# Bounding the outstanding indirect scatters of the routed rows into `hs` on the GpSimd queue

A Trainium2 kernel in raw Bass, reviewed for correctness before it was run.

## The reference

~~~python
import numpy as np
import jax
import jax.numpy as jnp
def _softmax(x, axis=-1):
    return jax.nn.softmax(x, axis=axis)
def _gelu(x):
    return jax.nn.gelu(x, approximate=True)
def _silu(x):
    return jax.nn.silu(x)
def _sigmoid(x):
    return jax.nn.sigmoid(x)
def _layernorm(x, axis=-1, eps=1e-05):
    m = jnp.mean(x, axis=axis, keepdims=True)
    v = jnp.var(x, axis=axis, keepdims=True)
    return (x - m) / jnp.sqrt(v + eps)
def _scatter_add(tgt, idx, src, axis=0):
    return tgt.at[idx].add(src)
def _segment_sum(src, seg, n):
    return jax.ops.segment_sum(src, seg, n)
kernel_name = 'mk_decoder_preln_d1_seqx_r4_a85ea0'
def setup_inputs(seed: int=0):
    np.random.seed(seed)
    _w = jnp.asarray
    def _rec_inputs():
        import jax
        import jax.numpy as jnp
        _rk = jax.random.key(seed)
        x = -0.0002928 + 1 * jax.random.normal(jax.random.fold_in(_rk, 1), (16, 128, 256), jnp.float32)
        _lenS = 128 - jax.random.randint(jax.random.fold_in(_rk, 7), (16,), 0, max(1, 128 // 4) + 1, jnp.int32)
        _lenS2 = 128 - jax.random.randint(jax.random.fold_in(_rk, 8), (16,), 0, max(1, 128 // 4) + 1, jnp.int32)
        _ctx_1024P = jax.random.normal(jax.random.fold_in(_rk, 11), (16, 16, 256), jnp.float32)
        _ctx_1024c = jax.random.dirichlet(jax.random.fold_in(_rk, 511), 0.3 * jnp.ones((16,), jnp.float32), (16, 128))
        _ctx_1024t = jnp.einsum('bsk,bkd->bsd', _ctx_1024c, _ctx_1024P)
        _ctx_1024t = _ctx_1024t * jax.lax.rsqrt(jnp.mean(jnp.square(_ctx_1024t)) + 1e-12) * 0.953939
        ctx_1024 = 4.13588e-05 + 0.999923 * (_ctx_1024t + 0.3 * jax.random.normal(jax.random.fold_in(_rk, 611), (16, 128, 256), jnp.float32))
        return (x, ctx_1024)
    x, ctx_1024 = _rec_inputs()
    def _L0_attn_setup():
        import jax, jax.numpy as jnp
        import numpy as np
        HEADS = 16
        HEAD_DIM = 64
        EMB = 256
        B, S = (4, 512)
        SCALE = 1.0 / 8.0
        MASK_PENALTY = -50.0
        key = jax.random.key(seed)
        ks = jax.random.split(key, 5)
        x = jax.random.normal(ks[0], (B, S, EMB), dtype=jnp.float32)
        Wq = jax.random.normal(ks[1], (EMB, HEADS * HEAD_DIM), dtype=jnp.float32) * 0.02
        Wk = jax.random.normal(ks[2], (EMB, HEADS * HEAD_DIM), dtype=jnp.float32) * 0.02
        Wv = jax.random.normal(ks[3], (EMB, HEADS * HEAD_DIM), dtype=jnp.float32) * 0.02
        Wr = jax.random.normal(ks[4], (HEADS * HEAD_DIM, EMB), dtype=jnp.float32) * 0.02
        return {'x': x, 'Wq': Wq, 'Wk': Wk, 'Wv': Wv, 'Wr': Wr}
    _L0_attn_all = _L0_attn_setup()
    _L0_attn_in = {k: v for k, v in _L0_attn_all.items() if k in ('Wq', 'Wk', 'Wv', 'Wr')}
    del _L0_attn_all
    def _L0_xattn_setup():
        import jax, jax.numpy as jnp
        import numpy as np
        HIDDEN = 256
        HEADS = 16
        HEAD_DIM = 64
        key = jax.random.key(seed)
        ks = jax.random.split(key, 7)
        B, Q, K = (2, 512, 1024)
        s = 1.0 / np.sqrt(HIDDEN)
        return {'query': jax.random.normal(ks[0], (B, Q, HIDDEN), dtype=jnp.float32), 'key': jax.random.normal(ks[1], (B, K, HIDDEN), dtype=jnp.float32), 'value': jax.random.normal(ks[2], (B, K, HIDDEN), dtype=jnp.float32), 'w_q': jax.random.normal(ks[3], (HIDDEN, HEADS * HEAD_DIM), dtype=jnp.float32) * s, 'w_k': jax.random.normal(ks[4], (HIDDEN, HEADS * HEAD_DIM), dtype=jnp.float32) * s, 'w_v': jax.random.normal(ks[5], (HIDDEN, HEADS * HEAD_DIM), dtype=jnp.float32) * s, 'w_o': jax.random.normal(ks[6], (HEADS * HEAD_DIM, HIDDEN), dtype=jnp.float32) * s}
    _L0_xattn_all = _L0_xattn_setup()
    _L0_xattn_in = {k: v for k, v in _L0_xattn_all.items() if k in ('w_q', 'w_k', 'w_v', 'w_o')}
    del _L0_xattn_all
    def _L0_ffn_setup():
        import jax, jax.numpy as jnp
        import numpy as np
        MODEL_DIM = 256
        HIDDEN = 512
        NUM_GROUPS = 2
        EXPERTS_PER_GP = 4
        NUM_EXPERTS = NUM_GROUPS * EXPERTS_PER_GP
        TOP_K = 2
        B, T = (2, 512)
        def _swiglu(x):
            a, b = jnp.split(x, 2, axis=-1)
            return jax.nn.silu(a) * b
        key = jax.random.key(seed)
        ks = jax.random.split(key, 7)
        s = 0.02
        return {'x': jax.random.normal(ks[0], (B, T, MODEL_DIM), jnp.float32), 'w_in': jax.random.normal(ks[1], (HIDDEN * 2, MODEL_DIM), jnp.float32) * s, 'w_out': jax.random.normal(ks[2], (MODEL_DIM, HIDDEN), jnp.float32) * s, 'w1': jax.random.normal(ks[3], (HIDDEN * 2, MODEL_DIM), jnp.float32) * s, 'w2': jax.random.normal(ks[4], (NUM_EXPERTS, MODEL_DIM, HIDDEN), jnp.float32) * s, 'wg': jax.random.normal(ks[5], (NUM_GROUPS, MODEL_DIM), jnp.float32) * s, 'we': jax.random.normal(ks[6], (NUM_EXPERTS, MODEL_DIM), jnp.float32) * s, 'gb': jnp.zeros((NUM_GROUPS,), jnp.float32), 'eb': jnp.zeros((NUM_EXPERTS,), jnp.float32)}
    _L0_ffn_all = _L0_ffn_setup()
    _L0_ffn_in = {k: v for k, v in _L0_ffn_all.items() if k in ('w_in', 'w_out', 'w1', 'w2', 'wg', 'we', 'gb', 'eb')}
    del _L0_ffn_all
    return {'x': x, 'ctx_1024': ctx_1024, 'L0_attn_Wq': _L0_attn_in['Wq'], 'L0_attn_Wk': _L0_attn_in['Wk'], 'L0_attn_Wv': _L0_attn_in['Wv'], 'L0_attn_Wr': _L0_attn_in['Wr'], 'L0_xattn_w_q': _L0_xattn_in['w_q'], 'L0_xattn_w_k': _L0_xattn_in['w_k'], 'L0_xattn_w_v': _L0_xattn_in['w_v'], 'L0_xattn_w_o': _L0_xattn_in['w_o'], 'L0_ffn_w_in': _L0_ffn_in['w_in'], 'L0_ffn_w_out': _L0_ffn_in['w_out'], 'L0_ffn_w1': _L0_ffn_in['w1'], 'L0_ffn_w2': _L0_ffn_in['w2'], 'L0_ffn_wg': _L0_ffn_in['wg'], 'L0_ffn_we': _L0_ffn_in['we'], 'L0_ffn_gb': _L0_ffn_in['gb'], 'L0_ffn_eb': _L0_ffn_in['eb']}
def reference(x, ctx_1024, L0_attn_Wq, L0_attn_Wk, L0_attn_Wv, L0_attn_Wr, L0_xattn_w_q, L0_xattn_w_k, L0_xattn_w_v, L0_xattn_w_o, L0_ffn_w_in, L0_ffn_w_out, L0_ffn_w1, L0_ffn_w2, L0_ffn_wg, L0_ffn_we, L0_ffn_gb, L0_ffn_eb):
    import jax
    import jax.numpy as jnp
    def _L0_attn_ref(x, Wq, Wk, Wv, Wr):
        import jax, jax.numpy as jnp
        import numpy as np
        HEADS = 16
        HEAD_DIM = 64
        EMB = 256
        B, S = (4, 512)
        SCALE = 1.0 / 8.0
        MASK_PENALTY = -50.0
        b, s, _ = x.shape
        q = (x @ Wq).reshape(b, s, HEADS, HEAD_DIM)
        k = (x @ Wk).reshape(b, s, HEADS, HEAD_DIM)
        v = (x @ Wv).reshape(b, s, HEADS, HEAD_DIM)
        scores = SCALE * jnp.einsum('bqhd,bkhd->bhqk', q, k)
        causal = jnp.triu(jnp.ones((s, s), dtype=x.dtype), k=1)
        scores = scores + MASK_PENALTY * causal
        attn = jax.nn.softmax(scores, axis=-1)
        out = jnp.einsum('bhqk,bkhd->bqhd', attn, v).reshape(b, s, HEADS * HEAD_DIM)
        return out @ Wr
    def _L0_xattn_ref(query, key, value, w_q, w_k, w_v, w_o):
        import jax, jax.numpy as jnp
        import numpy as np
        HIDDEN = 256
        HEADS = 16
        HEAD_DIM = 64
        B, Q, _ = query.shape
        Kl = key.shape[1]
        scale = HEAD_DIM ** (-0.5)
        q = (query @ w_q).reshape(B, Q, HEADS, HEAD_DIM).transpose(0, 2, 1, 3)
        k = (key @ w_k).reshape(B, Kl, HEADS, HEAD_DIM).transpose(0, 2, 1, 3)
        v = (value @ w_v).reshape(B, Kl, HEADS, HEAD_DIM).transpose(0, 2, 1, 3)
        scores = jnp.einsum('bhqd,bhkd->bhqk', q, k) * scale
        attn = jax.nn.softmax(scores, axis=-1)
        out = jnp.einsum('bhqk,bhkd->bhqd', attn, v)
        out = out.transpose(0, 2, 1, 3).reshape(B, Q, HEADS * HEAD_DIM)
        return out @ w_o
    def _L0_ffn_ref(x, w_in, w_out, w1, w2, wg, we, gb, eb):
        import jax, jax.numpy as jnp
        import numpy as np
        MODEL_DIM = 256
        HIDDEN = 512
        NUM_GROUPS = 2
        EXPERTS_PER_GP = 4
        NUM_EXPERTS = NUM_GROUPS * EXPERTS_PER_GP
        TOP_K = 2
        B, T = (2, 512)
        def _swiglu(x):
            a, b = jnp.split(x, 2, axis=-1)
            return jax.nn.silu(a) * b
        Bs, Ts, C = x.shape
        S = Bs * Ts
        flat = x.reshape(S, C)
        shared = _swiglu(flat @ w_in.T) @ w_out.T
        g_probs = jax.nn.softmax(flat @ wg.T + gb, axis=-1)
        g_idx = jnp.argmax(g_probs, axis=-1)
        e_logits = flat @ we.T + eb
        egid = jnp.arange(NUM_EXPERTS) // EXPERTS_PER_GP
        masked = jnp.where(g_idx[:, None] == egid[None, :], e_logits, -jnp.inf)
        e_probs = jax.nn.softmax(masked, axis=-1)
        g_prob = jnp.take_along_axis(g_probs, g_idx[:, None], axis=1)
        p_expert = e_probs * g_prob
        topv, topi = jax.lax.top_k(p_expert, TOP_K)
        w_se = jnp.zeros((S, NUM_EXPERTS), x.dtype).at[jnp.arange(S)[:, None], topi].add(topv)
        h = _swiglu(flat @ w1.T)
        routed = jnp.zeros_like(shared)
        for e in range(NUM_EXPERTS):
            routed = routed + h * w_se[:, e:e + 1] @ w2[e].T
        return (shared + routed).reshape(Bs, Ts, C)
    x = x + _L0_attn_ref(_layernorm(x, axis=-1), L0_attn_Wq, L0_attn_Wk, L0_attn_Wv, L0_attn_Wr)
    x = x + _L0_xattn_ref(_layernorm(x, axis=-1), ctx_1024, ctx_1024, L0_xattn_w_q, L0_xattn_w_k, L0_xattn_w_v, L0_xattn_w_o)
    x = x + _L0_ffn_ref(_layernorm(x, axis=-1), L0_ffn_w_in, L0_ffn_w_out, L0_ffn_w1, L0_ffn_w2, L0_ffn_wg, L0_ffn_we, L0_ffn_gb, L0_ffn_eb)
    return x
_drawn_inputs = setup_inputs
def setup_inputs(seed=0):
    import zlib
    import numpy as np
    out = dict(_drawn_inputs(seed))
    spreads = {'L0_ffn_gb': (0.0, 0.8), 'L0_ffn_eb': (0.0, 0.8)}
    factors = {'L0_attn_Wq': 8.0,
     'L0_attn_Wk': 8.0,
     'L0_ffn_w_in': 3.303,
     'L0_ffn_w_out': 3.15,
     'L0_ffn_w1': 8.0,
     'L0_ffn_w2': 8.0,
     'L0_ffn_wg': 8.0,
     'L0_ffn_we': 8.0}
    for name, (base, spread) in spreads.items():
        noise = np.random.default_rng([zlib.crc32(name.encode()), seed]).standard_normal(out[name].shape)
        drawn = base * np.exp(spread * noise) if base else spread * noise
        out[name] = jnp.asarray(drawn.astype(out[name].dtype))
    for name, factor in factors.items():
        out[name] = (out[name] * factor).astype(out[name].dtype)
    return out
~~~

## The kernel before

This version passed the check below.

Parts that the change does not touch are left out, as marked.

~~~python
from contextlib import ExitStack
import concourse.bass as bass
from concourse import mybir
F32 = mybir.dt.float32
F32R = mybir.dt.float32r
ACT = mybir.ActivationFunctionType
ALU = mybir.AluOpType
AX = mybir.AxisListType
P = 128
B, S, D = 16, 128, 256
HEADS, HD = 16, 64
INNER = HEADS * HD
HID = 512
GROUPS, PER_GROUP = 2, 4
NE = GROUPS * PER_GROUP
NG = GROUPS + NE
TOP_K = 2
EPS = 1e-5
MASK = -50.0
SCALE = HD ** -0.5
LARGE = 3e38
TPG = 4
GT = TPG * P
NGRP = B // TPG
KT = D // P
PAIRS = HEADS // 2
HT = HID // P
CHUNK = KT * INNER
WARM = 13
STAGES = 3
CHOICES = TOP_K
NT = (CHOICES * B * S + NE * (P - 1)) // P
SLOTS = NT * P
LOADS = 6
YGS = 12
BIG = 65536.0
BUFS = 3
HSLOTS = 12
def build(nc, x, ctxT, wq, wk, wv, wr, xq, xk, xv, xr, w1, win, wout, w2, wgate, bgate, out):
    ctx = ExitStack()
    with ctx:
        def sem(name):
            return ctx.enter_context(nc.semaphore(name))
        def sb(name, shape, dt=F32, stack=ctx):
            return stack.enter_context(nc.sbuf_tensor(name, shape, dt))
        def ps(name):
            return ctx.enter_context(nc.psum_tensor(name, [P, 2, 512], F32))
        xres = sb("xres", [P, B, D])
        stage = sb("stage", [P, STAGES, CHUNK])
        ident = sb("ident", [P, P])
        mask = sb("mask", [P, P])
        z = sb("z", [P, TPG, D])
        zhi = sb("zhi", [P, KT, GT], F32R)
        zlo = sb("zlo", [P, KT, GT], F32R)
        bnst = sb("bnst", [P, TPG, 6])
        mv = sb("mv", [P, TPG, 2])
        veps = sb("veps", [P, TPG])
        rstd = sb("rstd", [P, TPG])
        mhalf = sb("mhalf", [P, TPG])
        eps = sb("eps", [P, TPG])
        psS, psW, psT, psA = ps("psS"), ps("psW"), ps("psT"), ps("psA")
        x_first = [sem(f"x_first{t}") for t in range(TPG)]
        x_in = [sem(f"x_in{g}") for g in range(1, NGRP)]
        stage_in = [sem(f"stage_in{k}") for k in range(STAGES)]
        gate_in, ctx_in = sem("gate_in"), sem("ctx_in")
        zeroed, consts, ffn_ones, ffn_consts = sem("zeroed"), sem("consts"), sem("ffn_ones"), sem("ffn_consts")
        w_hi, w_lo, w_lo_pool = sem("w_hi"), sem("w_lo"), sem("w_lo_pool")
        g_hi, g_lo = sem("g_hi"), sem("g_lo")
        c_hi, c_lo = sem("c_hi"), sem("c_lo")
        bn_done, bn_seen, mv_done, eps_done, rstd_done, z_done = (
            sem("bn_done"), sem("bn_seen"), sem("mv_done"), sem("eps_done"), sem("rstd_done"), sem("z_done"))
        rstd_seen, z_centred = sem("rstd_seen"), sem("z_centred")
        zT_mm, z_hi, z_lo = sem("zT_mm"), sem("z_hi"), sem("z_lo")
        qk_mm, q_hi, q_lo, k_hi, k_lo = sem("qk_mm"), sem("q_hi"), sem("q_lo"), sem("k_hi"), sem("k_lo")
        v_mm, v_hi, v_lo = sem("v_mm"), sem("v_hi"), sem("v_lo")
        s_seen = sem("s_seen")
        s_mm, min_done, exp_done, recip_done, prob_done = (
            sem("s_mm"), sem("min_done"), sem("exp_done"), sem("recip_done"), sem("prob_done"))
        pT_mm, pT_hi, pT_lo = sem("pT_mm"), sem("pT_hi"), sem("pT_lo")
        oT_mm, oT_hi, oT_lo = sem("oT_mm"), sem("oT_hi"), sem("oT_lo")
        proj_mm, res_done = sem("proj_mm"), sem("res_done")
        gate_mm, gate_biased, gate_T, gate_copied, gate_step, gate_exp = (
            sem("gate_mm"), sem("gate_biased"), sem("gate_T"), sem("gate_copied"), sem("gate_step"), sem("gate_exp"))
        ab_mm, silu_done, h_done, h_hi, h_lo = (
            sem("ab_mm"), sem("silu_done"), sem("h_done"), sem("h_hi"), sem("h_lo"))
        shared_mm, shared_added = sem("shared_mm"), sem("shared_added")
        slots_zero, sel_done, slot_mm, slot_step, slots_known, experts_known, weights_known = (
            sem("slots_zero"), sem("sel_done"), sem("slot_mm"), sem("slot_step"), sem("slots_known"),
            sem("experts_known"), sem("weights_known"))
        scattered = sem("scattered")
        w2_copied, w2_hi, w2_lo, unsel_done = sem("w2_copied"), sem("w2_hi"), sem("w2_lo"), sem("unsel_done")
        w2_in = [sem(f"w2_in{k}") for k in range(HT)]
        hl_in = [sem(f"hl_in{i}") for i in range(LOADS)]
        hT_mm, hT_hi, hT_lo, y_mm, y_copied = sem("hT_mm"), sem("hT_hi"), sem("hT_lo"), sem("y_mm"), sem("y_copied")
        y_out = [sem(f"y_out{i}") for i in range(BUFS)]
        yg_in = [sem(f"yg_in{i}") for i in range(YGS)]
        added, stored = sem("added"), sem("stored")
        hs = nc.dram_tensor("hs", [SLOTS, HID], F32, kind="Internal").ap()
        ys = nc.dram_tensor("ys", [SLOTS, D], F32, kind="Internal").ap()
        w2_raw = nc.dram_tensor("w2_raw", [HT, P, NE * D], F32, kind="Internal").ap()
        def flat(ap):
            return ap.rearrange("p a b -> p (a b)")
        def rows(g):
            return xres[:, bass.ds(g * TPG, TPG), :]
        def row_tile(g, t):
            return flat(xres[:, bass.ds(g * TPG + t, 1), :])
        def product(o, lhs, rhs, start, stop, **kw):
            (lh, ll), (rh, rl) = lhs, rhs
            nc.tensor.matmul(o, lh, rl, start=start, stop=False, **kw)
            nc.tensor.matmul(o, lh, rh, start=False, stop=False, **kw)
            return nc.tensor.matmul(o, ll, rh, start=False, stop=stop, **kw)
        def ln_stats(dve, g, row_g, loaded=()):
            for t in range(TPG):
                if loaded:
                    dve.wait_ge(loaded[t], 16)
                nc.vector.bn_stats(bnst[:, t, :], row_tile(row_g, t)).then_inc(bn_done, 1)
            dve.wait_ge(bn_done, (g + 1) * TPG)
            dve.sem_inc(bn_seen, 1)
            for t in range(TPG):
                nc.vector.bn_aggr(mv[:, t, :], bnst[:, t, :]).then_inc(mv_done, 1)
        def ln_rows(dve, g, row_g):
            dve.wait_ge(rstd_done, g + 1)
            if not (isinstance(g, int) and g == 0):
                dve.wait_ge(zT_mm, g * KT)
            for t in range(TPG):
                nc.vector.tensor_scalar(z[:, t, :], row_tile(row_g, t), mv[:, t, 0:1], rstd[:, t:t + 1],
                                        ALU.subtract, ALU.mult).then_inc(z_done, 1)
        def ln_scale(pool, g):
            pool.wait_ge(mv_done, (g + 1) * TPG)
            nc.gpsimd.tensor_tensor(veps[:], mv[:, :, 1], eps[:], ALU.add).then_inc(eps_done, 1)
            pool.wait_ge(eps_done, g + 1)
            nc.gpsimd.tensor_tensor(rstd[:], veps[:], mhalf[:], ALU.pow).then_inc(rstd_done, 1)
        def ln_rows_pool(pool, g, row_g, tiles):
            if 0 in tiles:
                pool.wait_ge(rstd_done, g + 1)
                pool.wait_ge(zT_mm, g * KT)
                pool.sem_inc(rstd_seen, 1)
            for t in tiles:
                nc.gpsimd.tensor_tensor(z[:, t, :], row_tile(row_g, t), mv[:, t, 0:1].broadcast_to([P, D]),
                                        ALU.subtract).then_inc(z_centred, 1)
            pool.wait_ge(z_centred, g * TPG + tiles[-1] + 1 - TPG)
            for t in tiles:
                nc.gpsimd.tensor_tensor(z[:, t, :], z[:, t, :], rstd[:, t:t + 1].broadcast_to([P, D]),
                                        ALU.mult).then_inc(z_done, 1)
        def z_transposes(pe, g, banks):
            pe.wait_ge(z_done, (g + 1) * TPG)
            for k in range(KT):
                for t in range(TPG):
                    mm = nc.tensor.transpose(banks[:, k, t * P:(t + 1) * P], z[:, t, k * P:(k + 1) * P], ident[:])
                mm.then_inc(zT_mm, 1)
        def z_split_hi(act, g, banks, hi=None):
            hi = zhi if hi is None else hi
            for k in range(KT):
                act.wait_ge(zT_mm, g * KT + k + 1)
                nc.scalar.activation(hi[:, k, :], banks[:, k, :], ACT.Copy).then_inc(z_hi, 1)
        def z_split_lo(dve, g, banks, split=None):
            hi, lo = split or (zhi, zlo)
            for k in range(KT):
                dve.wait_ge(z_hi, g * KT + k + 1)
                nc.vector.tensor_tensor(lo[:, k, :], banks[:, k, :], hi[:, k, :].bitcast(F32),
                                        ALU.subtract).then_inc(z_lo, 1)
        def residual(dve, G, sub):
            dve.wait_ge(proj_mm, (G + 1) * PAIRS)
            for i in range(2):
                half = flat(xres[:, bass.ds((G - sub * NGRP) * TPG + 2 * i, 2), :])
                r = nc.vector.tensor_tensor(half, psA[:, i, :], half, ALU.add)
            r.then_inc(res_done, 1)
        L0 = 2 * NGRP
        def gate_logits(pe, g, z_g):
            pe.wait_ge(z_lo, (g + L0 + 1) * KT)
            for k in range(KT):
                mm = product(psW[0:NG, 0, :], (gws[0][:, k, :], gws[1][:, k, :]), (z_g[0][:, k, :], z_g[1][:, k, :]),
                             k == 0, k == KT - 1)
            mm.then_inc(gate_mm, 1)
        def token_half(pair, z_g, t, half, k):
            r, c = slice(t * P, (t + 1) * P), slice(half * HID, (half + 1) * HID)
            return product(pair[:, half, :], (z_g[0][:, k, r], z_g[1][:, k, r]), (w1s[0][:, k, c], w1s[1][:, k, c]),
                           k == 0, k == KT - 1)
        w1s = [sb(f"w1_{n}", [P, KT, 2 * HID], F32R) for n in ("hi", "lo")]
        graw = sb("graw", [P, KT, NG])
        gbias = sb("gbias", [NG, 1])
        gws = [sb(f"gw_{n}", [P, KT, NG], F32R) for n in ("hi", "lo")]
        PIECES = [f"{w} {half}" for w, half in
                  (("wq", "lower"), ("wk", "lower"), ("wv", "lower"), ("wv", "upper"), ("wq", "upper"), ("wr", "lower"),
                   ("wk", "upper"), ("wr", "upper"),
                   ("xq", "lower"), ("xk", "lower"), ("xv", "lower"), ("xv", "upper"), ("xr", "lower"), ("xq", "upper"),
                   ("xk", "upper"), ("xr", "upper"), ("w1", "lower"), ("w1", "upper"))]
        PIECES += ["win", "wout"]
        BY_POOL = ("wk upper", "wr lower", "wr upper", "xv upper", "xr lower", "xk upper", "xr upper",
                   "w1 lower")
        def wait_lo(eng, name):
            before = PIECES[:PIECES.index(name) + 1]
            by_pool = sum(n in BY_POOL for n in before)
            if name in BY_POOL:
                eng.wait_ge(w_lo_pool, by_pool)
            else:
                eng.wait_ge(w_lo, len(before) - by_pool)
        def piece(n, shape):
            return stage[:, n % STAGES, 0:shape[1] * shape[2]].rearrange("p (a b) -> p a b", a=shape[1])
        def load(sp, n, src):
            if n >= STAGES:
                wait_lo(sp, PIECES[n - STAGES])
            sp.dma_start(piece(n, src.shape), src).then_inc(stage_in[n % STAGES], 16)
        def weights_hi(act, n, dst, scale=1.0):
            act.wait_ge(stage_in[n % STAGES], 16 * (n // STAGES + 1))
            nc.scalar.activation(dst, piece(n, dst.shape), ACT.Copy, scale=scale).then_inc(w_hi, 1)
        def weights_lo(dve, n, dst, hi, scale=1.0):
            dve.wait_ge(w_hi, n + 1)
# ... lines 209 to 217 left out
        H_AT = (6, 7, 8, 9, 10, 11, 0, 1, 2, 3, 4, 5)
# ... lines 219 to 221 left out
        with att:
# ... lines 223 to 241 left out
            Q, K, V = 0, 1, 2
            HC, HP = INNER // 2, PAIRS // 2
# ... lines 244 to 251 left out
            N_SELF = len(pieces)
# ... lines 253 to 255 left out
            N_ATT = len(pieces)
# ... lines 257 to 259 left out
            SWAPS = {(0, 0): ("wq upper", "wr lower"), (0, 1): ("wk upper",), (0, 2): ("wr upper",),
# ... lines 261 to 264 left out
            STEPS = 2 * NGRP * PAIRS
            PEEL = 3
            LN_AT = PEEL
            GATE_AT = (2 * NGRP - 1, 4)
            N_CONST = 4
# ... lines 270 to 666 left out
                        out_project((j - 2) % PAIRS, j % 2)
                    if j < TPG:
                        pe.wait_ge(q_lo, s + 2)
                        if j == 0:
                            wait_lo(pe, f"{'wx'[sub]}v upper")
                        v_project(sub, 1, j, 0)
                    if j == PAIRS - 2:
                        pe.wait_ge(q_lo, s + 2)
                        pe.wait_ge(k_lo, s + 2)
                        z_transposes(pe, G + 1, psW)
                    if j == PAIRS - 1 and after < 2:
                        v_first_half(after, G + 1)
                z_transposes(pe, 0, psW)
                qk_project(0, 0, 0)
                v_first_half(0, 0)
                step(0, 0, 0, 0, depth=0)
                for j in range(1, PEEL):
                    step(0, 0, j, 0, depth=min(j, 2))
                with pe.Fori(0, NGRP - 1) as G:
                    for j in range(PEEL, PAIRS):
                        step(0, G, j, 0)
                    for j in range(PEEL):
                        step(0, G + 1, j, 0)
                for j in range(PEEL, PAIRS):
                    step(0, NGRP - 1, j, 1)
                for j in range(PEEL):
                    step(1, NGRP, j, 1)
                with pe.Fori(NGRP, 2 * NGRP - 1) as G:
                    for j in range(PEEL, PAIRS):
                        step(1, G, j, 1)
                    for j in range(PEEL):
                        step(1, G + 1, j, 1)
                for j in range(PEEL, PAIRS):
                    step(1, 2 * NGRP - 1, j, 2)
                p_transposes(STEPS)
                out_project(PAIRS - 2, 0)
                wait_lo(pe, "w1 lower")
                wait_lo(pe, "w1 upper")
                pe.wait_ge(exp_done, 2 * STEPS)
                for k in range(KT):
                    token_half(psS, (zhi, zlo), 0, 0, k)
                weighted_values(STEPS, PAIRS - 1)
                for k in range(KT):
                    mm = token_half(psS, (zhi, zlo), 0, 1, k)
                mm.then_inc(ab_mm, 1)
                pe.wait_ge(oT_lo, 2 * STEPS)
                out_project(PAIRS - 1, 1)
        ffn = ExitStack()
        with ffn:
            def fb(name, shape, dt=F32):
                return sb(name, shape, dt, ffn)
            def hi_lo(name, shape):
                return fb(f"{name}_hi", shape, F32R), fb(f"{name}_lo", shape, F32R)
            wouts = hi_lo("wout", [P, HT, D])
            w2s = hi_lo("w2", [P, HT, NE * D])
            wins = (wq_hi, wq_lo)
            zs = [(zhi, zlo), hi_lo("z1", [P, KT, GT]), hi_lo("z2", [P, KT, GT]), (zhi, zlo)]
            hids = hi_lo("hid", [P, HT, GT])
            silu = fb("silu", [P, 2, GT])
            logitsT = fb("logitsT", [NG, GT])
            logits = fb("logits", [P, B, NG])
            probs = fb("probs", [P, B, NG])
            gmax = fb("gmax", [P, B])
            emax = fb("emax", [P, B, GROUPS])
            gsum = fb("gsum", [P, B])
            esum = fb("esum", [P, B, GROUPS])
            chosen = fb("chosen", [P, B, GROUPS])
            picked = fb("picked", [P, B, GROUPS])
            coef = fb("coef", [P, B, GROUPS])
            above = fb("above", [P, HID])
            ties = fb("ties", [P, HID])
            rank = fb("rank", [P, B, NE])
            wse = fb("wse", [P, B, NE])
            sel = fb("sel", [P, B, NE], F32R)
            unsel = fb("unsel", [P, B, NE])
            earlier = fb("earlier", [P, NE, NE])
            before = fb("before", [P, P], F32R)
            ones = fb("ones", [P, P], F32R)
            thresholds = fb("thresholds", [P, B])
            slot_ids = fb("slot_ids", [1, NT])
            tiles_of = fb("tiles_of", [P, NE])
            base = fb("base", [P, NE])
            ends = fb("ends", [P, NE])
            pos = mask[:].rearrange("p (t e) -> p t e", e=NE)
            chosen_pos = fb("chosen_pos", [P, CHOICES, B])
            slot = fb("slot", [P, CHOICES, B], mybir.dt.int32)
            weight = fb("weight", [P, CHOICES, B])
            expert_of = fb("expert_of", [1, NT])
            offsets = fb("offsets", [1, NT], mybir.dt.int32)
            def scratch(t, n):
                return t[:, n * B * NE:(n + 1) * B * NE].rearrange("p (t e) -> p t e", e=NE)
            low, high, match1, match2 = scratch(above, 0), scratch(above, 1), scratch(ties, 0), scratch(ties, 1)
            full = above[:, 2 * B * NE:3 * B * NE].rearrange("p (e t) -> p e t", t=B)
            before_e = above[:, 3 * B * NE:3 * B * NE + NE * NE].rearrange("p (a b) -> p a b", a=NE)
            passed = logitsT[0:1, 0:NT * NE].rearrange("p (i e) -> p i e", e=NE)
            def h_slot(T):
                if T < HSLOTS:
                    return chunk(H_AT[T])
                if T < HSLOTS + 2:
                    return flat(z[:, 2 * (T - HSLOTS):2 * (T - HSLOTS) + 2, :])
                return (above, ties)[T - HSLOTS - 2][:]
            slots_ps = psW[:, 0, 0:(B + 1) * NE].rearrange("p (t e) -> p t e", e=NE)
            ABS = [psS, psT]
            T_BANKS = [psS[:, 0, :], psS[:, 1, :], psW[:, 0, :]]
            Y_BANKS = [psT[:, 0, 0:D], psT[:, 1, 0:D], psW[:, 1, 0:D]]
            def hT(n, i):
                b = i % BUFS
                return w1s[n][:, b // 2, (b % 2) * HID:(b % 2 + 1) * HID].rearrange("p (k t) -> p k t", k=HT)
            def hl(i):
                return chunk(i % LOADS)
            def y_rows(i):
                return z[:, i % BUFS, :]
            def yg(n):
                return chunk(LOADS + n % YGS // 2)[:, (n % 2) * D:(n % 2 + 1) * D]
            GSTEPS = 19
            N0 = PIECES.index("wout")
            late = [(late_sources[0], wouts[0][:], wouts[1][:])]
            W2_PARTS = [(k, slice(c * INNER, (c + 1) * INNER)) for k in range(HT) for c in range(2)]
            ROUND = (range(0, 3 * TPG), range(3 * TPG, B))
            UNITS = ["H0", "H1", "H2", "H3", "S00", "S01", "S02", "S03", "H4", "H5", "H6", "H7", "H8", "H9", "H10", "H11",
                     "H12", "H13", "H14", "H15", "S10", "S11", "S12", "S13", "S20", "S21", "S22", "S23",
                     "S30", "S31", "S32", "S33"]
            S_UNITS = [n for n in UNITS if n[0] == "S"]
            def s_before(u):
                return sum(n[0] == "S" for n in UNITS[:u])
            block2 = ffn.enter_context(nc.Block())
            @block2.sync
            def _(sp):
                sp.wait_ge(w2_copied, 16)
                for k in range(HT):
                    sp.dma_start(w2s[1][:, k, :].bitcast(F32), w2_raw[k]).then_inc(w2_in[k], 16)
                sp.wait_ge(scattered, B * CHOICES * 16)
                def load_slots(i):
                    if i >= LOADS:
                        sp.wait_ge(hT_mm, i - LOADS + 1)
                    sp.dma_start(hl(i), hs[i * P:(i + 1) * P, :]).then_inc(hl_in[i % LOADS], 16)
                for i in range(LOADS):
                    load_slots(i)
                for i in range(NT):
                    if i + LOADS < NT:
                        load_slots(i + LOADS)
                    sp.wait_ge(y_copied, i + 1)
                    sp.dma_start(ys[i * P:(i + 1) * P, :], y_rows(i)).then_inc(y_out[i % BUFS], 16)
                for T in range(B):
                    sp.wait_ge(added, CHOICES * (T + 1))
                    sp.dma_start(out[T * P:(T + 1) * P, :], xres[:, T, :]).then_inc(stored, 16)
                sp.wait_ge(stored, 16 * B)
            @block2.gpsimd
            def _(pool):
                ln_scale(pool, L0 + 1)
                nc.gpsimd.memset(earlier[:], 1.0).then_inc(ffn_ones, 1)
                nc.gpsimd.memset(before[:].bitcast(F32), 1.0).then_inc(ffn_ones, 1)
                nc.gpsimd.memset(ones[:].bitcast(F32), 1.0).then_inc(ffn_ones, 1)
                pool.wait_ge(ffn_ones, 3)
                nc.gpsimd.affine_select(out=earlier[:], in_=earlier[:], compare_op=ALU.is_gt, fill=0.0, base=0,
                                        pattern=[[1, NE], [-1, NE]], channel_multiplier=0).then_inc(ffn_consts, 1)
                nc.gpsimd.affine_select(out=before[:], in_=before[:].bitcast(F32), compare_op=ALU.is_gt, fill=0.0, base=0,
                                        pattern=[[1, P]], channel_multiplier=-1).then_inc(ffn_consts, 1)
                nc.gpsimd.iota(thresholds[:], pattern=[[P, B]], base=0, channel_multiplier=0,
                               allow_small_or_imprecise_dtypes=True).then_inc(ffn_consts, 1)
                nc.gpsimd.iota(slot_ids[:], pattern=[[1, NT]], base=0, channel_multiplier=0,
                               allow_small_or_imprecise_dtypes=True).then_inc(ffn_consts, 1)
                ln_scale(pool, L0 + 2)
                ln_scale(pool, L0 + 3)
                pool.wait_ge(slots_zero, 16)
                pool.wait_ge(slots_known, 1)
                for T in range(B):
                    u = UNITS.index(f"H{T}")
                    pool.wait_ge(h_done, u + 1)
                    for c in range(CHOICES):
                        d = nc.gpsimd.indirect_dma_start(
                            hs[:, :], bass.IndirectOffsetOnAxis(ap=slot[:, c, T:T + 1], axis=0), h_slot(T), None,
                            bounds_check=SLOTS - 1, oob_is_err=False)
                        d.then_inc(scattered, 16)
                for b in range(BUFS):
                    pool.wait_ge(y_out[b], (NT // BUFS) * 16)
                for n in range(B * CHOICES):
                    if n >= YGS:
                        pool.wait_ge(added, n - YGS + 1)
                    nc.gpsimd.indirect_dma_start(
                        yg(n), None, ys[:, :], bass.IndirectOffsetOnAxis(ap=slot[:, n % CHOICES, n // CHOICES:n // CHOICES + 1], axis=0),
                        bounds_check=SLOTS - 1, oob_is_err=False).then_inc(yg_in[n % YGS], 16)
            @block2.scalar
            def _(act):
                def unit(u):
                    act.wait_ge(ab_mm, u + 1)
                    if u >= 2:
                        if UNITS[u - 2][0] == "S":
                            act.wait_ge(h_lo, s_before(u - 1))
                        else:
                            act.wait_ge(h_done, u - 1)
                    nc.scalar.activation(silu[:, u % 2, :], ABS[u % 2][:, 0, :], ACT.Silu).then_inc(silu_done, 1)
                def split(name):
                    u, g, m = UNITS.index(name), int(name[1]), int(name[2])
                    act.wait_ge(h_done, u + 1)
                    if g:
                        act.wait_ge(shared_mm, g)
                    nc.scalar.activation(hids[0][:, m, :], silu[:, u % 2, :], ACT.Copy).then_inc(h_hi, 1)
                def w2_hi_part(i):
                    k, c = W2_PARTS[i]
                    act.wait_ge(w2_in[k], 16)
                    nc.scalar.activation(w2s[0][:, k, c], w2s[1][:, k, c].bitcast(F32), ACT.Copy).then_inc(w2_hi, 1)
                def bias(g):
                    act.wait_ge(gate_mm, g + 1)
                    if g:
                        act.wait_ge(gate_T, g)
                    nc.scalar.activation(logitsT[:], psW[0:NG, 0, :], ACT.Identity, bias=gbias[:, 0:1]).then_inc(gate_biased, 1)
                def exps(r):
                    tiles = slice(ROUND[r][0], ROUND[r][-1] + 1)
                    act.wait_ge(gate_step, r * GSTEPS + 4)
                    nc.scalar.activation(flat(probs[:, tiles, :]), flat(logits[:, tiles, :]), ACT.Exp).then_inc(gate_exp, 1)
                    act.preload_act_table(ACT.Silu)
                bias(0)
                unit(0)
                unit(1)
                weights_hi(act, N0, late[0][1])
                unit(2)
                z_split_hi(act, 1 + L0, psW, zs[1][0])
                unit(3)
                w2_hi_part(0)
                unit(4)
                bias(1)
                split("S00")
                unit(5)
                z_split_hi(act, 2 + L0, psW, zs[2][0])
                split("S01")
                unit(6)
                bias(2)
                split("S02")
                unit(7)
                z_split_hi(act, 3 + L0, psW, zs[3][0])
                split("S03")
                unit(8)
                bias(3)
                exps(0)
                w2_hi_part(1)
                unit(9)
                w2_hi_part(2)
                exps(1)
                unit(10)
                w2_hi_part(3)
                unit(11)
                w2_hi_part(4)
                unit(12)
                w2_hi_part(5)
                unit(13)
                w2_hi_part(6)
                unit(14)
                w2_hi_part(7)
                for u in range(15, UNITS.index("S10") + 1):
                    unit(u)
                for m in range(HT):
                    unit(UNITS.index(f"S1{m}") + 1)
                    split(f"S1{m}")
                split("S20")
                def expert_hi(i):
                    act.wait_ge(hT_mm, i + 1)
                    if i >= BUFS:
                        act.wait_ge(y_mm, i - BUFS + 1)
                    nc.scalar.activation(flat(hT(0, i)), T_BANKS[i % BUFS], ACT.Copy).then_inc(hT_hi, 1)
                def copy_rows(i):
                    act.wait_ge(y_mm, i + 1)
                    if i >= BUFS:
                        act.wait_ge(y_out[i % BUFS], 16 * (i // BUFS))
                    nc.scalar.activation(y_rows(i), Y_BANKS[i % BUFS], ACT.Copy).then_inc(y_copied, 1)
                expert_hi(0)
                expert_hi(1)
                for i in range(NT):
                    if i + 2 < NT:
                        expert_hi(i + 2)
                    copy_rows(i)
                u = UNITS.index("S21")
                unit(u)
                for name in UNITS[u + 1:]:
                    unit(UNITS.index(name))
                    split(UNITS[UNITS.index(name) - 1])
                split(UNITS[-1])
            @block2.vector
            def _(dve):
                def chain(signal, before):
                    count = [before]
                    def link(ins):
                        count[0] += 1
                        ins.then_inc(signal, 1)
                    def linked():
                        dve.wait_ge(signal, count[0])
                    return link, linked
                def wide(ap, n):
                    return ap.unsqueeze(len(ap.shape)).broadcast_to([*ap.shape, n])
                def of_round(r):
                    tiles = slice(ROUND[r][0], ROUND[r][-1] + 1)
                    by_group = [t[:, tiles, GROUPS:NG].rearrange("p t (g e) -> p t g e", g=GROUPS) for t in (logits, probs)]
                    return tiles, logits[:, tiles, 0:GROUPS], by_group[0], probs[:, tiles, 0:GROUPS], by_group[1]
                def gate_maxima(r):
                    tiles, lg, le, _, _ = of_round(r)
                    link, linked = chain(gate_step, r * GSTEPS)
                    link(nc.vector.tensor_reduce(gmax[:, tiles], lg, AX.X, ALU.max))
                    link(nc.vector.tensor_reduce(emax[:, tiles], le, AX.X, ALU.max))
                    linked()
                    link(nc.vector.tensor_tensor(lg, lg, wide(gmax[:, tiles], GROUPS), ALU.subtract))
                    link(nc.vector.tensor_tensor(le, le, wide(emax[:, tiles], PER_GROUP), ALU.subtract))
                def gate_ranks(r):
                    tiles, _, _, pg, pe4 = of_round(r)
                    n = len(ROUND[r])
                    gsum_, esum_, chosen_, coef_, picked_ = (t[:, tiles] for t in (gsum, esum, chosen, coef, picked))
                    above_, ties_ = (t[:, 0:n * GROUPS * PER_GROUP * PER_GROUP].rearrange(
                        "p (t a b) -> p t a b", a=PER_GROUP, b=PER_GROUP) for t in (above, ties))
                    rank4 = rank[:, tiles].rearrange("p t (g e) -> p (t g) e", g=GROUPS)
                    link, linked = chain(gate_step, r * GSTEPS + 4)
                    dve.wait_ge(gate_exp, r + 1)
                    link(nc.vector.tensor_reduce(gsum_, pg, AX.X, ALU.add))
                    link(nc.vector.tensor_reduce(esum_, pe4, AX.X, ALU.add))
                    linked()
                    link(nc.vector.reciprocal(gsum_, gsum_))
                    link(nc.vector.reciprocal(esum_, esum_))
                    linked()
                    link(nc.vector.tensor_tensor(pg, pg, wide(gsum_, GROUPS), ALU.mult))
                    linked()
                    link(nc.vector.tensor_tensor(picked_[:, :, 0], pg[:, :, 0], pg[:, :, 1], ALU.is_ge))
                    link(nc.vector.tensor_tensor(picked_[:, :, 1], pg[:, :, 0], pg[:, :, 1], ALU.is_lt))
                    linked()
                    link(nc.vector.tensor_tensor(chosen_, picked_, pg, ALU.mult))
                    linked()
                    link(nc.vector.tensor_tensor(coef_, chosen_, esum_, ALU.mult))
                    linked()
                    link(nc.vector.tensor_tensor(wse[:, tiles].rearrange("p t (g e) -> p t g e", g=GROUPS), pe4,
                                                 wide(coef_, PER_GROUP), ALU.mult))
                    linked()
                    p_ = wse[:, tiles].rearrange("p t (g e) -> p (t g) e", g=GROUPS)
                    this = wide(p_, PER_GROUP)
                    other = p_.unsqueeze(2).broadcast_to([P, n * GROUPS, PER_GROUP, PER_GROUP])
                    link(nc.vector.tensor_tensor(above_, other, this, ALU.is_gt))
                    link(nc.vector.tensor_tensor(ties_, other, this, ALU.is_equal))
                    linked()
                    link(nc.vector.tensor_tensor(ties_, ties_, earlier[:, 0:PER_GROUP, 0:PER_GROUP].unsqueeze(1).broadcast_to(
                        [P, n * GROUPS, PER_GROUP, PER_GROUP]), ALU.mult))
                    linked()
                    link(nc.vector.tensor_tensor(above_, above_, ties_, ALU.add))
                    linked()
                    link(nc.vector.tensor_reduce(rank4, above_, AX.X, ALU.add))
                    linked()
# ... lines 1008 to 1019 left out
                def unit(u):
                    name = UNITS[u]
                    dve.wait_ge(silu_done, u + 1)
                    if name[0] == "H":
                        T = int(name[1:])
# ... lines 1025 to 1160 left out
                def add_routed(T):
                    dve.wait_ge(shared_added, 2 * (T // TPG + 1))
                    for c in range(CHOICES):
                        n = T * CHOICES + c
                        dve.wait_ge(yg_in[n % YGS], 16 * (n // YGS + 1))
                        if c:
# ... lines 1167 to 1176 left out
            def _(pe):
                def unit(name):
# ... lines 1179 to 1186 left out
                    if name[0] == "H":
                        T = int(name[1:])
# ... lines 1189 to 1294 left out
def kernel(**inputs):
# ... lines 1296 to 1316 left out
    args = [nc.dram_tensor(n, v.shape, _mybir.dt.from_np(v.dtype), kind="ExternalInput").ap() for n, v in arrays.items()]
    out = nc.dram_tensor("out", (tokens, d), _mybir.dt.float32, kind="ExternalOutput").ap()
# ... lines 1319 to 1322 left out
~~~

## The change

The routed hidden rows go to the DRAM buffer `hs` by 32 indirect DMAs, two for each of the 16 token tiles, all issued from GpSimd. The change limits how many of them are outstanding at once to `IN_FLIGHT = 2`. Before it issues scatter n, the GpSimd program waits until the count on `scattered` shows that scatter n - 2 is done. The sync engine's wait for all 32 scatters before it reads `hs` stays as it was.

~~~diff
--- before.py
+++ after.py
@@ -34,8 +34,9 @@
 LOADS = 6
 YGS = 12
 BIG = 65536.0
 BUFS = 3
+IN_FLIGHT = 2
 HSLOTS = 12
 def build(nc, x, ctxT, wq, wk, wv, wr, xq, xk, xv, xr, w1, win, wout, w2, wgate, bgate, out):
     ctx = ExitStack()
     with ctx:
@@ -833,8 +834,10 @@
                 for T in range(B):
                     u = UNITS.index(f"H{T}")
                     pool.wait_ge(h_done, u + 1)
                     for c in range(CHOICES):
+                        if T * CHOICES + c >= IN_FLIGHT:
+                            pool.wait_ge(scattered, 16 * (T * CHOICES + c - IN_FLIGHT + 1))
                         d = nc.gpsimd.indirect_dma_start(
                             hs[:, :], bass.IndirectOffsetOnAxis(ap=slot[:, c, T:T + 1], axis=0), h_slot(T), None,
                             bounds_check=SLOTS - 1, oob_is_err=False)
                         d.then_inc(scattered, 16)
~~~

## The check

The check is the build for the chip, then a run in the instruction-level simulator with its race detector on. The run must end, and the outputs must be finite and agree with the reference within bounds. The ways it can end:

A. it passes
B. a data race: two accesses to the same memory (SBUF, PSUM or DRAM) that nothing orders, a PSUM bank conflict among them
C. a semaphore race: a wait that different increments can meet, or an increment or clear that is not ordered with a wait and can change what the wait sees
D. deadlock or hang: instructions wait on each other for ever, whether the build finds the cycle, the simulator stops, or the run times out
E. NaN or inf turns up in an output or on the way
F. wrong values: finite, but they differ from the reference by more than the check allows
G. a read of memory that was never written or still holds another tile's data, or an access out of bounds
H. the build refuses the kernel: no space, an operand or instruction that the hardware rules do not allow, or a check of the builder such as low-precision accumulation
I. the chip stops the program with an error

## The review, before the run

**What changed.** Only the GpSimd scatter loop of `block2` changes. With n = `T * CHOICES + c`, running 0 to 31, it gains `pool.wait_ge(scattered, 16 * (T * CHOICES + c - IN_FLIGHT + 1))` for n ≥ 2, so the threshold is 16(n - 1). No operand, shape or arithmetic changes.

**Reachability of the waits.** At n = 2 the threshold is 16 and scatters 0 and 1 are issued, for a maximum of 32. At n = 31 the threshold is 480 and 31 scatters are issued, for a maximum of 496. Each wait can be met by DMAs already issued. Those DMAs had their inputs ready through `slots_known`, `slots_zero` and `h_done`. GpSimd waits here on nothing that needs a later GpSimd instruction, so there is no cycle.

**Which increments meet the waits.** All 32 DMAs signal one semaphore: `d.then_inc(scattered, 16)`.
- Before the change its only wait was `sp.wait_ge(scattered, B * CHOICES * 16)`, which is 512, the whole total. That value needs every increment, so completion order could not matter.
- At n = 2, scatters 0 and 1 are both in flight and the threshold is 16. Scatter 1 alone can meet it, as can scatter 0 alone, or a mix of partial counts from both.
- At n = 3 the threshold is 32 with three scatters issued. Increments of scatters 1 and 2 can stand in for some of scatter 0's while scatter 0 is still moving.
- In general the wait asks for n - 1 completions out of n issued, and any one may be missing. It does not prove that scatter n - 2 landed.

**Does anything order the completions?** Sharing the GpSimd queue does not. The Trainium skill's "DMA: Bandwidth & Descriptors" says that a DMA's increments come from up to 16 engines finishing independently. It also says that two in-flight DMAs sharing a semaphore can satisfy a threshold meant for the earlier one, and it asks for one semaphore per in-flight slot.

The rest of this kernel keeps that rule where slots are reused. `hl_in[i % LOADS]`, `y_out[i % BUFS]` and `yg_in[n % YGS]` are arrays with one semaphore per slot. The `yg_in` gathers are also indirect DMAs on GpSimd. `stored`, like the old `scattered`, is shared but awaited only at its total.

**Does data depend on the ambiguous wait?** It appears not.
- `h_slot(T)` gives 16 distinct places: 12 chunks, two halves of `z`, then `above` and `ties`. No slot is refilled between scatters.
- `load_slots` reuses chunks only after the wait for 512. `y_rows` and `yg` come later still.
- Values should therefore stay right even if scatters complete out of order. A checker of semaphore use can still object to the wait itself.

**Checked and safe.**
- The index tile `slot` is guarded by `slots_known` and is not rewritten by the scatter loop.
- The zero fill of `hs` is guarded by `pool.wait_ge(slots_zero, 16)`.
- The bounds arguments, the offset shapes and the destination `hs` are the same as in the version that passed.
- The later `y_out` waits still total 13 per buffer: `NT` is 39 and `BUFS` is 3.
- No PSUM bank is touched, and no on-chip allocation is added.
- A slower GpSimd loop only delays the sync engine's loads, which wait for the full 512.
- Numerics are identical.

**Least trusted place.** The new intermediate `pool.wait_ge(scattered, ...)` deserves the least trust. Two unordered DMAs are outstanding on one semaphore whenever it runs, and its first execution, at T = 1, c = 0, is already ambiguous. It passes only if the checker takes the GpSimd queue as completing in order, or ignores waits that guard no data.

Chances: A 17%, B 3%, C 75%, D 2%, E 0.5%, F 1%, G 0.5%, H 0.5%, I 0.5%.

Forecast: C

## The result

The version failed with a semaphore race.

~~~text
SemaphoreRace: Pool (I-6294) waits for semaphore $176 scattered >= 16, which can be met by Pool (I-6287) (incremented it to 16) and also by Pool (I-6290) (incremented it to 32): on hardware the wait may pass after either.
~~~

## The repair

A later version passed the same check. Against the failing version:

~~~diff
--- before.py
+++ after.py
@@ -29,19 +29,18 @@
 WARM = 13
 STAGES = 3
 CHOICES = TOP_K
 NT = (CHOICES * B * S + NE * (P - 1)) // P
 SLOTS = NT * P
 LOADS = 6
 YGS = 12
 BIG = 65536.0
 BUFS = 3
-IN_FLIGHT = 2
 HSLOTS = 12
 def build(nc, x, ctxT, wq, wk, wv, wr, xq, xk, xv, xr, w1, win, wout, w2, wgate, bgate, out):
     ctx = ExitStack()
     with ctx:
         def sem(name):
             return ctx.enter_context(nc.semaphore(name))
         def sb(name, shape, dt=F32, stack=ctx):
             return stack.enter_context(nc.sbuf_tensor(name, shape, dt))
         def ps(name):
@@ -82,19 +81,19 @@
         proj_mm, res_done = sem("proj_mm"), sem("res_done")
         gate_mm, gate_biased, gate_T, gate_copied, gate_step, gate_exp = (
             sem("gate_mm"), sem("gate_biased"), sem("gate_T"), sem("gate_copied"), sem("gate_step"), sem("gate_exp"))
         ab_mm, silu_done, h_done, h_hi, h_lo = (
             sem("ab_mm"), sem("silu_done"), sem("h_done"), sem("h_hi"), sem("h_lo"))
         shared_mm, shared_added = sem("shared_mm"), sem("shared_added")
         slots_zero, sel_done, slot_mm, slot_step, slots_known, experts_known, weights_known = (
             sem("slots_zero"), sem("sel_done"), sem("slot_mm"), sem("slot_step"), sem("slots_known"),
             sem("experts_known"), sem("weights_known"))
-        scattered = sem("scattered")
+        scattered = [sem(f"scattered{c}") for c in range(CHOICES)]
         w2_copied, w2_hi, w2_lo, unsel_done = sem("w2_copied"), sem("w2_hi"), sem("w2_lo"), sem("unsel_done")
         w2_in = [sem(f"w2_in{k}") for k in range(HT)]
         hl_in = [sem(f"hl_in{i}") for i in range(LOADS)]
         hT_mm, hT_hi, hT_lo, y_mm, y_copied = sem("hT_mm"), sem("hT_hi"), sem("hT_lo"), sem("y_mm"), sem("y_copied")
         y_out = [sem(f"y_out{i}") for i in range(BUFS)]
         yg_in = [sem(f"yg_in{i}") for i in range(YGS)]
         added, stored = sem("added"), sem("stored")
         hs = nc.dram_tensor("hs", [SLOTS, HID], F32, kind="Internal").ap()
         ys = nc.dram_tensor("ys", [SLOTS, D], F32, kind="Internal").ap()
@@ -790,19 +789,20 @@
             S_UNITS = [n for n in UNITS if n[0] == "S"]
             def s_before(u):
                 return sum(n[0] == "S" for n in UNITS[:u])
             block2 = ffn.enter_context(nc.Block())
             @block2.sync
             def _(sp):
                 sp.wait_ge(w2_copied, 16)
                 for k in range(HT):
                     sp.dma_start(w2s[1][:, k, :].bitcast(F32), w2_raw[k]).then_inc(w2_in[k], 16)
-                sp.wait_ge(scattered, B * CHOICES * 16)
+                for c in range(CHOICES):
+                    sp.wait_ge(scattered[c], B * 16)
                 def load_slots(i):
                     if i >= LOADS:
                         sp.wait_ge(hT_mm, i - LOADS + 1)
                     sp.dma_start(hl(i), hs[i * P:(i + 1) * P, :]).then_inc(hl_in[i % LOADS], 16)
                 for i in range(LOADS):
                     load_slots(i)
                 for i in range(NT):
                     if i + LOADS < NT:
                         load_slots(i + LOADS)
@@ -829,24 +829,24 @@
                                allow_small_or_imprecise_dtypes=True).then_inc(ffn_consts, 1)
                 ln_scale(pool, L0 + 2)
                 ln_scale(pool, L0 + 3)
                 pool.wait_ge(slots_zero, 16)
                 pool.wait_ge(slots_known, 1)
                 for T in range(B):
                     u = UNITS.index(f"H{T}")
                     pool.wait_ge(h_done, u + 1)
                     for c in range(CHOICES):
-                        if T * CHOICES + c >= IN_FLIGHT:
-                            pool.wait_ge(scattered, 16 * (T * CHOICES + c - IN_FLIGHT + 1))
+                        if T:
+                            pool.wait_ge(scattered[c], 16 * T)
                         d = nc.gpsimd.indirect_dma_start(
                             hs[:, :], bass.IndirectOffsetOnAxis(ap=slot[:, c, T:T + 1], axis=0), h_slot(T), None,
                             bounds_check=SLOTS - 1, oob_is_err=False)
-                        d.then_inc(scattered, 16)
+                        d.then_inc(scattered[c], 16)
                 for b in range(BUFS):
                     pool.wait_ge(y_out[b], (NT // BUFS) * 16)
                 for n in range(B * CHOICES):
                     if n >= YGS:
                         pool.wait_ge(added, n - YGS + 1)
                     nc.gpsimd.indirect_dma_start(
                         yg(n), None, ys[:, :], bass.IndirectOffsetOnAxis(ap=slot[:, n % CHOICES, n // CHOICES:n // CHOICES + 1], axis=0),
                         bounds_check=SLOTS - 1, oob_is_err=False).then_inc(yg_in[n % YGS], 16)
             @block2.scalar
~~~

## Which parts matter

Each of these was run through the same check:

- the repair without its part at lines 38 to 38 (from `IN_FLIGHT = 2`) of the failing version: passed the check

## Why

**The fault.** The change turns a semaphore that was awaited only at its total into one that is also awaited part-way, with two unordered DMAs outstanding. These lines cause it together:

- `pool.wait_ge(scattered, 16 * (T * CHOICES + c - IN_FLIGHT + 1))`
- `d.then_inc(scattered, 16)`

All 32 scatters add 16 to the same `scattered`. Write n for `T * CHOICES + c`. The threshold is 16(n - 1), and n scatters have been issued by then, for a maximum count of 16n.

**The message, counted out.** A threshold of 16 occurs only at n = 2, which is T = 1, c = 0. Two scatters have been issued before it, n = 0 and n = 1. They are the two increments that the message reports as bringing the count to 16 and to 32.

The wait is meant to show that scatter 0 is done. To the checker, scatter 1 alone can also raise the count to 16. Being issued from one engine does not order their completions, so the count does not say which one finished. The checker says "on hardware the wait may pass after either" and stops there.

Later trips have the same shape. At n = 3 the threshold is 32, and increments of scatters 1 and 2 can stand in for some of scatter 0's. The run stopped at the first case, so the later ones follow from the code and were not reported.

The old wait, `sp.wait_ge(scattered, B * CHOICES * 16)`, asks for 512 = 32 × 16. That needs every increment, so completion order cannot matter. The version with only that wait passed.

**The repair.** These lines remove the fault:

- `scattered = [sem(f"scattered{c}") for c in range(CHOICES)]` gives each choice its own semaphore.
- `d.then_inc(scattered[c], 16)` splits the increments, so consecutive scatters use different semaphores.
- `pool.wait_ge(scattered[c], 16 * T)`, under `if T:`, asks for everything issued so far on that semaphore. Before scatter (T, c) exactly T scatters have used `scattered[c]`, for a maximum of 16T.

Each wait now has one way to be met, and it proves that scatter (T - 1, c), which is scatter n - 2, is done. At most one DMA is outstanding per semaphore and two in all. The limit of two is kept and now means what it says, so this is a cure of the wait rather than a way of silencing the checker.

The sync engine's loop, `sp.wait_ge(scattered[c], B * 16)`, follows from the split. It still requires all increments, 256 on each of two semaphores, before `hs` is loaded. Its old form was not the fault.

Removing `IN_FLIGHT = 2` plays no part: the repair without that deletion passed the check. The other lines were not run separately.

**Not settled.** No run shows whether limiting the scatters to two is useful. The version without any limit passed, so this check does not need it. A longer list of semaphores, one per outstanding scatter for a larger limit, was not run.

## On a chip

The early pass is real on a chip: the Trainium skill's "DMA: Bandwidth & Descriptors" says that two in-flight DMAs sharing a semaphore can let a wait pass before the earlier one has landed. In the code shown no data hangs on this wait, since `h_slot(T)` gives sixteen distinct places and the sync engine waits for all 512 before it reads `hs`, so wrong values are not expected and the main loss is that more than two scatters could be partly in flight. That second point rests on the printed code only, some of which is left out, and no chip run is shown.

## The review in hindsight

The forecast was right, and it named the exact wait: "its first execution, at T = 1, c = 0, is already ambiguous." The deciding step was to set the threshold against the amount already issued: "At n = 2, scatters 0 and 1 are both in flight and the threshold is 16." It then refused to take the shared GpSimd queue as an order of completion. The comparison with the old wait at 512 explained why the same semaphore had been harmless before.

Keeping "can data go wrong" apart from "can the wait be met two ways" was also useful. The first answer was probably no, and the review did not let it settle the second.

One statement is too narrow. "In general the wait asks for n - 1 completions out of n issued, and any one may be missing" treats increments as whole DMAs. The review had itself allowed "a mix of partial counts from both" at n = 2. With partial counts several scatters may each be incomplete when the wait passes, with up to 16 increments missing between them. This does not alter the verdict.

## What to carry to other kernels

When a change adds an intermediate wait on a DMA semaphore, compare the threshold with the total increments that can have been issued by that point, from whichever engine issues them. If the threshold is lower, more than one in-flight DMA may be able to meet it, and issuing them all from one engine does not order their completions. Give each outstanding slot its own semaphore and wait for everything issued on it, as the repair does with `scattered[c]`. A semaphore that was safe when awaited only at its full total needs a fresh look once any earlier wait is added.
